# A change to a kernel

A Trainium2 kernel in raw Bass. Each change is traced through the code before it is run; then its result is given, and at the end why.

## The inputs

From the reference program:

~~~python
kernel_name = 'mk_xattn_ffn_d1_seqx_r4_08d96b'
~~~

The reference program's inputs, by name, type and shape:

~~~text
x: float32 [16, 256, 256]
ctx_1024: float32 [16, 256, 256]
L0_xattn_w_q: float32 [256, 256]
L0_xattn_w_k: float32 [256, 256]
L0_xattn_w_v: float32 [256, 256]
L0_xattn_w_o: float32 [256, 256]
L0_ffn_q_node_w: float32 [15, 256]
L0_ffn_q_node_b: float32 [15]
L0_ffn_q_w1: float32 [16, 256, 64]
L0_ffn_q_b1: float32 [16, 64]
L0_ffn_q_w2: float32 [16, 64, 256]
L0_ffn_q_b2: float32 [16, 256]
L0_ffn_k_node_w: float32 [15, 256]
L0_ffn_k_node_b: float32 [15]
L0_ffn_k_w1: float32 [16, 256, 64]
L0_ffn_k_b1: float32 [16, 64]
L0_ffn_k_w2: float32 [16, 64, 256]
L0_ffn_k_b2: float32 [16, 256]
L0_ffn_v_node_w: float32 [15, 256]
L0_ffn_v_node_b: float32 [15]
L0_ffn_v_w1: float32 [16, 256, 64]
L0_ffn_v_b1: float32 [16, 64]
L0_ffn_v_w2: float32 [16, 64, 256]
L0_ffn_v_b2: float32 [16, 256]
~~~

## The kernel

This version passes the check below. Parts that the changes do not touch are left out, as marked.

~~~python
from contextlib import ExitStack
import concourse.bass as bass
import numpy as np
from concourse import mybir
FP, BF, FR, I32 = mybir.dt.float32, mybir.dt.bfloat16, mybir.dt.float32r, mybir.dt.int32
ALU, ACT, AX = mybir.AluOpType, mybir.ActivationFunctionType, mybir.AxisListType
P = 128
NB, S, D = 16, 256, 256
T = S // P
C = D // P
NH = 16
DK = D // NH
HQ = 32 // DK
PARTS = 4
KS = PARTS * DK
TREES, LEAVES, NODES, HID = 3, 16, 15, 64
TL = TREES * LEAVES
RUN = P
NTOK = NB * S
BLOCKS = (NTOK - LEAVES) // RUN + LEAVES
BLOCKS += -BLOCKS % 8
ROWS = BLOCKS * RUN
EPS = 1e-5
WIDE = 3
Q_FACTOR = (2.0 ** 126, 2.0 ** 80, 2.0 ** 34), (2.0 ** -12, 2.0 ** -58, 2.0 ** -104)
K_FACTOR = (-2.0 ** -103, -2.0 ** -57, -2.0 ** -11), (-2.0 ** 35, -2.0 ** 81, -2.0 ** 127)
KN = KS + (P + WIDE - 1) // WIDE
KM = KN + 2
SC = DK ** -0.5
SC2 = D ** -0.5
PAIRS = NH // 2
STACKS = 4
QP, KP = 3, 2
UNLOADS = 16 * (QP + KP)
LAG = 3
RING = 3
SLOTS = 0, 1, 2, 4, 5, 6
NAL = 25
PIECES = 4
FIRST = 8
U = 4
UP = 8
KB = 13
XB = 8
QB = XB // 2
AHEAD = 2
TABLE2 = 3, 7
PAIRB = BLOCKS // 2
QUADB = BLOCKS // 4
W2, B1 = C * HID, C * HID + D
WROW = B1 + 1
def build(nc, x, ctxT, wqT, wkT, wvT, woT, nodeT, nodeb, leafw1, leafw2, out):
    ctx = ExitStack()
    scope = ExitStack()
    with ctx:
        def sb(name, shape, dt=FP, at=ctx):
            return at.enter_context(nc.sbuf_tensor(name, shape, dt))
        def sem(name):
            return ctx.enter_context(nc.semaphore(name))
        def sems(name, n=2):
            return [sem(f"{name}{i}") for i in range(n)]
        xs_dram = [nc.dram_tensor(f"xs_dram{t}", [ROWS, D], FP, kind="Internal").ap() for t in range(TREES)]
        parts_dram = [nc.dram_tensor(f"parts_dram{i}", [2, C, QP, P, S], FP, kind="Internal").ap() for i in range(2)]
        ys_dram = [nc.dram_tensor(f"ys_dram{t}", [ROWS, D], FP, kind="Internal").ap() for t in range(TREES)]
        x1_dram = nc.dram_tensor("x1_dram", [NTOK, D], FP, kind="Internal").ap()
        ident = sb("ident", [P, P])
# ... lines 67 to 71 left out
        wl0 = sb("wl0", [P, LEAVES, WROW])
# ... lines 73 to 78 left out
        smask, lidx, npg, npsum, first, moved, delta, dstep, inside0, inside1, owner, owned = (
            sb(n, [P, TL]) for n in ("smask", "lidx", "npg", "npsum", "first", "moved", "delta", "dstep",
                                     "inside0", "inside1", "owner", "owned"))
# ... lines 82 to 89 left out
        pairs = [ctx.enter_context(nc.psum_tensor(f"banks{i}", [P, 2, 512], FP)) for i in range(4)]
        banks = [pairs[i // 2][:, i % 2, :] for i in range(8)]
        def at(name, shape, dt=FP):
            return sb(name, shape, dt, scope)
# ... lines 94 to 124 left out
        g2 = at("g2", [P, T * TREES, NODES, 2])
        l2, l3 = at("l2", [P, T * TREES, 4]), at("l3", [P, T * TREES, 8])
        oh = [at(f"oh{i}", [P, T * TREES * LEAVES], BF) for i in range(2)]
        xn2s = [at(f"xn2s{i}", [P, T, D]) for i in range(RING)]
        b2raw, zero = at("b2raw", [P, TREES, D]), at("zero", [P, 3 * D])
        scope.close()
        tables = sb("tables", [P, 2 * LEAVES * WROW])
        wl = [wl0[:]] + [tables[:, t * LEAVES * WROW:(t + 1) * LEAVES * WROW].rearrange("p (l n) -> p l n", l=LEAVES)
                         for t in range(2)]
        wb1 = [sb(f"wb1{i}", [P, 2, W2]) for i in range(UP)]
        wb2 = [sb(f"wb2{i}", [P, WROW - W2]) for i in range(UP)]
        xb = [sb(f"xb{i}", [P, 4, D]) for i in range(QB)]
        xbT = [sb(f"xbT{i}", [P, C, 4, P]) for i in range(2)]
        hT = [sb(f"hT{i}", [P, 2, P]) for i in range(2)]
        yb = [sb(f"yb{i}", [P, 4, D]) for i in range(QB)]
        q_all, k_all = (sb(n, [P, NB, T * D]) for n in ("q_all", "k_all"))
        carved = [0]
        def carve(n, *shape):
            first = carved[0]
            carved[0] += n
            assert carved[0] <= 2 * LEAVES * WROW
            part = tables[:, first:first + n]
            return part.rearrange("p (t d) -> p t d", t=shape[0]) if shape else part
        vr = [carve(T * D, T) for _ in range(U)]
        qT, kT = ([carve(C * S) for _ in range(2)] for _ in "qk")
        pr = [carve(T * S, T) for _ in range(2)]
        prT = [carve(T * S, T) for _ in range(2)]
        m2, mb2, sum2, rsum2 = ([carve(T) for _ in range(2)] for _ in range(4))
# ... lines 153 to 177 left out
        (xbT_ps, xbT_sb, h_ps, h_sb, y_ps, y_sb, w_cp, b2_zero, b2_in, b2_hi, b2_lo, b2_sb, pmod_sb, sel_sb2) = (
            sem(n) for n in ("xbT_ps xbT_sb h_ps h_sb y_ps y_sb w_cp b2_zero b2_in b2_hi b2_lo b2_sb pmod_sb "
                             "sel_sb2").split())
        xb_in, y_out = sems("xb_in", QB), sems("y_out", QB)
        xb_first = sem("xb_first")
        q_in, k_in, k_late = sem("q_in"), sem("k_in"), sems("k_late", NB - KB)
# ... lines 184 to 188 left out
        def ge(eng, semaphore, value):
            if not isinstance(value, int) or value > 0:
                eng.wait_ge(semaphore, value)
        def apart(eng):
            eng.sem_inc(passed)
        def pipeline(step):
            for b in range(NB + 3):
                step(b, b // 2, b % 2)
        def zero_from(b):
            return 3 * (b + 2) if b <= 4 else 18 + 2 * (b - 4)
        def by_page(ap):
            return ap.rearrange("(s g) d -> s g d", g=BLOCKS)
        def al(m, k):
            return NAL * m + k
        def scattered(eng, tree, m):
            eng.wait_ge(scat[tree][m % RING], 16 * T * (m // RING + 1))
        def lag(b):
            return LAG + 1 if b < NB - 1 else LAG
        def st_banks(b, p):
            return S_BANKS if PAIRS * b + p >= PAIRS * (NB - 2) + 5 and p % 2 == 1 else ST_BANKS
        def has(b, k):
            return 0 <= b + k < NB
        def upto(b, k):
            return min(b + k + 1, NB)
        def ge_edge(eng, semaphore, b, k):
            ge(eng, semaphore, upto(b, k))
        NCONST = 3
        WARM, FILL, FILL_K, FILL_X = 36, 6, 24, 8
        IDLE = 14, 24, 30, 8, 16, 70, 24
        NALC = 11
        S_BANKS, ST_BANKS, W_BANKS, G6, G7 = pairs[0], pairs[1], banks[4:6], banks[6], banks[7]
        block = ctx.enter_context(nc.Block())
        @block.sync
        def _(sp):
            def load_x(b, s):
                ge(sp, xn_done, T * (b - 1))
                sp.dma_start(xt[s][:], x[bass.ds(b * S, S), :].rearrange("(t p) d -> p t d", p=P)).then_inc(x_in[s], 16)
            def load_c(b, s):
                ge(sp, v_ps, b - 1)
                sp.dma_start(ct[s][:], ctxT[bass.ds(b * D, D), :].rearrange("(c p) k -> p c k", p=P)).then_inc(c_in[s], 16)
            def load_xr(b, s):
                ge(sp, x1_sb, b - 1)
                sp.dma_start(xr[s][:], x[bass.ds(b * S, S), :].rearrange("(t p) d -> p t d", p=P)).then_inc(xr_in[s], 16)
            def landed(n):
                return 16 * STACKS * n
            def unload(b, n, s, m):
                hi, lo, hi_sem, lo_sem = ((q_hi, q_lo, qh_sb, ql_sb), (k_hi, k_lo, kh_sb, kl_sb))[m]
                if m == 0:
                    for r in range(4):
                        ge(sp, stacked[r][s], landed(n))
                sp.wait_ge(hi_sem, b + 1)
                sp.wait_ge(lo_sem, b + 1)
                for r, part in enumerate((hi, lo, hi) if m == 0 else (hi, lo)):
                    sp.dma_start(parts_dram[s][m, :, r].rearrange("c p k -> p c k"), part[s][:].bitcast(FP)).then_inc(unloaded[s], 16)
            def stack(b, s, r, ms=(0, 1)):
                ge(sp, st_ps, PAIRS * (b - 2) + 2 * r + 2)
                c, par = r // HQ, r % HQ
                hs = slice(4 * r, 4 * r + 4)
                for m, full in enumerate((q4, k4)):
                    src = parts_dram[s][m, c].rearrange("r (d e n) k -> e (r d) (n k)", e=HQ, n=4)[par]
                    if m in ms:
                        for x in range(2):
                            first = x * DK if m == 0 else 0
                            sp.dma_start(full[s][2 * DK * x:2 * DK * (x + 1), hs, :].bitcast(FP).rearrange("p h k -> p (h k)"),
                                         src[first:first + 2 * DK, :]).then_inc(stacked[r][s], 16)
            def zero_pages(b):
                k = 3 if b <= 3 else 2
                done = zeroed_first if b <= 3 else zeroed[b % 2]
                for tree in range(TREES):
                    sp.dma_start(by_page(xs_dram[tree])[:, zero_from(b):zero_from(b + 1), :],
                                 zero[:, 0:k * D].rearrange("p (r d) -> p r d", d=D)).then_inc(done, 16)
            def zero_after(b):
                sp.wait_ge(zeroed[b % 2], 16 * TREES * ((b - 4) // 2))
                zero_pages(b)
            def load_table(t, k):
                ls = slice(k * LEAVES // PIECES, (k + 1) * LEAVES // PIECES)
                sp.dma_start(wl[t][:, ls, 0:W2], leafw1[t, :, ls, :]).then_inc(wt_late[t], 16)
                for half in (0, HID):
                    sp.dma_start(wl[t][half:half + HID, ls, W2:WROW], leafw2[t, 0:HID, ls, :]).then_inc(wt_late[t], 16)
            def first_weights(k):
                ls = slice(k * LEAVES // FIRST, (k + 1) * LEAVES // FIRST)
                sp.dma_start(wl0[:, ls, 0:W2], leafw1[0, :, ls, :]).then_inc(wt_late[0], 16)
                for half in (0, HID):
                    sp.dma_start(wl0[half:half + HID, ls, W2:WROW], leafw2[0, 0:HID, ls, :]).then_inc(wt_late[0], 16)
                if k == 0:
                    sp.wait_ge(b2_zero, 1)
                    for row in range(0, P, 32):
                        sp.dma_start(b2raw[row:row + LEAVES, :, :],
                                     leafw2[:, HID, :, 0:D].rearrange("t l d -> l t d")).then_inc(b2_in, 16)
            def step(b, n, u):
                if b == NB - 1:
# ... lines 280 to 352 left out
            def quad_rows(ap, q):
                return by_page(ap)[:, 4 * q:4 * q + 4, :]
            def load_quad(q):
                ge(sp, xbT_ps, q - QB + 1)
                rows = quad_rows(xs_dram[q // QUADB], q % QUADB)
                if q == 0:
                    sp.dma_start(xb[0][:, 0:2, :], rows[:, 0:2, :]).then_inc(xb_first, 16)
                    sp.dma_start(xb[0][:, 2:4, :], rows[:, 2:4, :]).then_inc(xb_in[0], 16)
                else:
                    sp.dma_start(xb[q % QB][:], rows).then_inc(xb_in[q % QB], 16)
            def store_quad(q):
                sp.wait_ge(y_sb, q + 1)
                sp.dma_start(quad_rows(ys_dram[q // QUADB], q % QUADB), yb[q % QB][:]).then_inc(y_out[q % QB], 16)
            sp.wait_ge(zeroed[0], 16 * TREES * 8)
            sp.wait_ge(zeroed[1], 16 * TREES * 7)
# ... lines 368 to 382 left out
            def rows(ap, b):
                return ap[bass.ds(b * S, S), :].rearrange("(t p) d -> p t d", p=P)
            def load_x1r(i, u):
                b = i * U + u
                ge(sp, res_sb, T * (b - U + 1))
                sp.dma_start(x1r[u][:], rows(x1_dram, b)).then_inc(x1r_in[u], 16)
            def store_final(i, u):
                b = i * U + u
                sp.wait_ge(res_sb, T * (b + 1))
                sp.dma_start(rows(out, b), res[u][:]).then_inc(r_out[u], 16)
# ... lines 393 to 404 left out
        def _(pe):
            mm = nc.tensor.matmul
            def project(ps, w, actT):
                for o in range(C):
                    for c in range(C):
                        last = mm(ps[:, o * S:o * S + S], w[:, c, o * P:o * P + P], actT(c),
                                  start=(c == 0), stop=(c == C - 1))
                return last
            def scores(b, n, u, j):
                if j % 2 == 0:
                    pe.wait_ge(stacked[j // 2][1 - u], 16 * STACKS * (n + 1 + u))
                if j == 0 and b == 0:
                    pe.wait_ge(k_rows[1], 1)
                    pe.wait_ge(q_rows[1], 1)
                ge(pe, max_sb, PAIRS * (b + 1) + j)
                for e in range(2):
                    t, ps, q, k = 2 * j + e, S_BANKS[:, e, :], q4[1 - u], k4[1 - u]
                    mm(ps[:, 0:S], q[0:KN, t, P:S], k[0:KN, t, :], start=True, stop=True)
                    last = mm(ps[:, S:S + P], q[0:KN, t, 0:P], k[0:KN, t, 0:P], start=True, stop=True)
                last.then_inc(s_ps, 1)
            def scores_T(b, u, p):
                if p == 0:
                    pe.wait_ge(m_row, 32 * (b + 1))
                turn = PAIRS * b + p
                ge(pe, exp_sb, turn if turn < PAIRS * (NB - 2) + 5 else turn - 1)
                for e in range(2):
                    t, ps, q, k = 2 * p + e, st_banks(b, p)[:, e, :], q4[u], k4[u]
                    mm(ps[:, 0:S], k[0:KM, t, 0:P], q[0:KM, t, :], start=True, stop=True)
                    last = mm(ps[:, S:S + P], k[0:KM, t, P:S], q[0:KM, t, P:S], start=True, stop=True)
                last.then_inc(st_ps, 1)
# ... lines 435 to 449 left out
            def rows_of(b, par):
                pe.wait_ge(nd_sb, HQ * (b - 1) + par + 1)
                for t in range(T):
                    for c in range(C):
                        last = nc.tensor.transpose(W_BANKS[par][:, (t * C + c) * P:(t * C + c) * P + P],
                                                   nd[par][:, c * S + t * P:c * S + t * P + P], ident[:])
                last.then_inc(ndT_ps, 1)
            def rank(b, u):
                pe.wait_ge(oh_sb, b - 2)
                ge(pe, ml_sb, upto(b, 0))
                o = oh[1 - u]
                mm(G6[:, 128:128 + TL], trib[:], o[:, 0:TL], start=True, stop=True)
                mm(G6[:, 192:192 + TL], trib[:], o[:, TL:2 * TL], start=True, stop=False)
                mm(G6[:, 192:192 + TL], onesb[:], o[:, 0:TL], start=False, stop=True)
                mm(G6[:, 256:256 + TL], onesb[:], o[:, 0:TL], start=True, stop=False)
                mm(G6[:, 256:256 + TL], onesb[:], o[:, TL:2 * TL], start=False, stop=True
                   ).then_inc(rank_ps, 1)
            def maxima_T(b, u):
                pe.wait_ge(max_sb, PAIRS * (b + 1))
                ge(pe, xnT_sb, upto(b, 2))
                ge_edge(pe, sc_sb, b, -3)
                for t in range(T):
                    last = nc.tensor.transpose(G6[0:NH, t * P:t * P + P], mneg[u][:, t, :], ident[:])
                last.then_inc(mT_ps, 1)
            def warm(n):
                for _ in range(n):
                    mm(S_BANKS[:, 0, 0:P], onesb[:], onesb[:], start=True, stop=True)
# ... lines 477 to 592 left out
            def transpose_in(b):
                pe.wait_ge(xn_done, T * (b + 1))
                ge(pe, xnT_sb, b)
                for t in range(T):
                    for c in range(C):
                        last = nc.tensor.transpose(G6[:, c * S + t * P:c * S + t * P + P],
                                                   xn[b % 2][:, t, c * P:c * P + P], ident[:])
                last.then_inc(xnT_ps, 1)
# ... lines 601 to 637 left out
            pe.wait_ge(leafdiag_sb, TREES)
            pe.wait_ge(x1_sb, NB)
            mm(G7[:, 0:TREES * BLOCKS], onesb[:], leafdiag[:].rearrange("p r b -> p (r b)"),
               start=True, stop=True).then_inc(leaf_ps, 1)
            warm(IDLE[6])
            Q = TREES * QUADB
            def block_T(q):
                w = q % QB
                if q == 0:
                    pe.wait_ge(xb_first, 16)
                else:
                    pe.wait_ge(xb_in[w], 16 * (q // QB + 1))
                ge(pe, xbT_sb, q)
                for m in range(4):
                    if q == 0 and m == 2:
                        pe.wait_ge(xb_in[0], 16)
                    for c in range(C):
                        last = nc.tensor.transpose(banks[c][:, m * P:m * P + P], xb[w][:, m, c * P:c * P + P], ident[:])
                last.then_inc(xbT_ps, 1)
            def block_h(q):
                pe.wait_ge(xbT_sb, q + 1)
                pe.wait_ge(w_cp, 8 * (q + 1))
                ge(pe, h_sb, 2 * (q - 1))
                for r in range(2):
                    for c in range(C):
                        for e in range(2):
                            last = mm(banks[2 + q % 2][e * HID:(e + 1) * HID, r * P:r * P + P],
                                      wb1[(2 * q + r) % UP][:, e, c * HID:c * HID + HID], xbT[q % 2][:, c, 2 * e + r, :],
                                      start=(c == 0), stop=(c == C - 1))
                last.then_inc(h_ps, 1)
            def block_out(q):
                pe.wait_ge(h_sb, 2 * (q + 1))
                ge(pe, y_sb, q - 1)
                if q == 0:
                    pe.wait_ge(b2_sb, 2 * TREES)
                    pe.wait_ge(sel_sb2, 1)
                for r in range(2):
                    for e in range(2):
                        half = slice(e * HID, (e + 1) * HID)
                        mm(pairs[2 + q % 2][:, e, r * D:r * D + D], hT[q % 2][half, r, :],
                           wb2[(2 * q + r) % UP][half, 0:D], start=True, stop=False)
                    for e in range(2):
                        half, page = slice(e * HID, (e + 1) * HID), 4 * q + 2 * e + r
                        last = mm(pairs[2 + q % 2][:, e, r * D:r * D + D], sel[half, page:page + 1].to_broadcast([HID, P]),
                                  b2t[half, q // QUADB, :], start=False, stop=True)
                last.then_inc(y_ps, 1)
            block_T(0)
            block_T(1)
            block_h(0)
            for q in range(Q):
                if q + 2 < Q:
                    block_T(q + 2)
                if q + 1 < Q:
                    block_h(q + 1)
                block_out(q)
            pe.wait_ge(y_sb, Q)
            def transposes(i, u):
                b = i * U + u
                if b == 0:
                    pe.wait_ge(q_in, 16 * NB * T)
                    pe.wait_ge(k_in, 16 * KB * T)
                if b >= KB:
                    pe.wait_ge(k_late[b - KB], 16 * T)
                for ps, src, done, free in ((banks[0], q_all, tq_ps, qT_sb), (banks[1], k_all, tk_ps, kT_sb)):
                    ge(pe, free, b)
                    for t in range(T):
                        for c in range(C):
                            last = nc.tensor.transpose(ps[:, c * S + t * P:c * S + t * P + P],
                                                       src[:, b, t * D + c * P:t * D + c * P + P], ident[:])
                    last.then_inc(done, 1)
            def scores(i, u):
                b, w = i * U + u, u % 2
                pe.wait_ge(qT_sb, b + 1)
                pe.wait_ge(kT_sb, b + 1)
                ge(pe, e2_sb, T * (b - 1))
                for t in range(T):
                    for c in range(C):
                        last = mm(banks[2 + w][:, t * S:t * S + S], qT[w][:, c * S + t * P:c * S + t * P + P],
                                  kT[w][:, c * S:c * S + S], start=(c == 0), stop=(c == C - 1))
                last.then_inc(s2_ps, 1)
            def probs_T(i, u):
                b, w = i * U + u, u % 2
                pe.wait_ge(e2_sb, T * (b + 1))
                ge(pe, pT_sb, b - 1)
                for qt in range(T):
                    for kt in range(T):
                        last = nc.tensor.transpose(banks[4 + w][:, kt * S + qt * P:kt * S + qt * P + P],
                                                   pr[w][:, qt, kt * P:kt * P + P], ident[:])
                last.then_inc(pT_ps, 1)
            def values(i, u):
                b, w = i * U + u, u % 2
                pe.wait_ge(pT_sb, b + 1)
                pe.wait_ge(v_in[u], 32 * (i + 1))
                ge(pe, res_sb, T * (b - 1))
                for t in range(T):
                    for kt in range(T):
                        last = mm(banks[6 + w][:, t * D:t * D + D], prT[w][:, kt, t * P:t * P + P], vr[u][:, kt, :],
                                  start=(kt == 0), stop=(kt == T - 1))
                last.then_inc(o_ps, 1)
            def finals(i, more):
                for u in range(U):
                    if u + 2 < U or more:
                        transposes(i + (u + 2) // U, (u + 2) % U)
                    probs_T(i, u)
                    if u + 1 < U or more:
                        scores(i + (u + 1) // U, (u + 1) % U)
                    values(i, u)
# ... lines 745 to 752 left out
        def _(act):
            def exps(b, p):
                act.wait_ge(st_ps, PAIRS * b + p + 1)
                if p % 2 == 0:
                    ge(act, pv_ps, 4 * (b - 1) + p // 2 + 1)
                nc.scalar.activation(pt[:, 2 * p:2 * p + 2, :], st_banks(b, p)[:, :, 0:S + P], ACT.Exp,
                                     scale=SC).then_inc(exp_sb, 1)
            def weighed(b, par):
                act.wait_ge(pv_ps, 4 * (b - 1) + 3 + par)
                ge(act, ndT_ps, HQ * (b - 2) + par + 1)
                nc.scalar.copy(nd[par][:], W_BANKS[par][:]).then_inc(nd_sb, 1)
            def step(b, n, u):
                for j in range(PAIRS):
                    if j == 0 and has(b, -1) and b < NB:
                        exps(b - 1, 4)
                    if j == 0 and has(b, 2):
                        act.wait_ge(xnT_ps, b + 3)
                        ge(act, q_ps, b + 2)
                        nc.scalar.copy(xnT[:], G6[:]).then_inc(xnT_sb, 1)
                    if j == 2 and has(b, 2):
                        act.wait_ge(q_ps, b + 3)
                        ge(act, unloaded[u], UNLOADS * (n + 1))
                        nc.scalar.copy(q_hi[u][:].rearrange("p c k -> p (c k)"), G7[:]).then_inc(qh_sb, 1)
                    if j == 3 and has(b, -1):
                        weighed(b, 0)
                    if j == 7 and has(b, -1):
                        act.wait_ge(aT_ps, b)
                        ge(act, wo_ps, b - 1)
                        nc.scalar.copy(aT[:], W_BANKS[1][:]).then_inc(aT_sb, 1)
                    if j == 4 and has(b, 2):
                        act.wait_ge(k_ps, b + 3)
                        nc.scalar.copy(k_hi[u][:].rearrange("p c k -> p (c k)"), G7[:]).then_inc(kh_sb, 1)
                    if j == 5 and has(b, -1):
                        weighed(b, 1)
                    if j == 5 and has(b, -2):
                        act.wait_ge(xn2T_ps, b - 1)
                        ge(act, node_ps, b - 2)
                        nc.scalar.copy(xn2T[:], G6[:]).then_inc(xn2T_sb, 1)
                    if j == 6 and has(b, 1):
                        act.wait_ge(v_ps, b + 2)
# ... lines 793 to 809 left out
            for dst, src, landed in ((wk, wkT, wk_in), (wq, wqT, wq_in), (wv, wvT, weights), (wo, woT, weights)):
                act.dma_start(dst[:], src.rearrange("(c p) n -> p c n", p=P)).then_inc(landed, 16)
            act.dma_start(ndT[:], nodeT.rearrange("(c p) n -> p c n", p=P)).then_inc(weights, 16)
            for t in range(T):
                act.dma_start(ndb[:, t, :], nodeb.to_broadcast([P, TREES * NODES])).then_inc(weights, 16)
            def high(part, ps, ready, count, done):
                act.wait_ge(ready, count)
                nc.scalar.copy(part[:].rearrange("p c k -> p (c k)"), ps[:]).then_inc(done, 1)
            def ramp():
                act.wait_ge(k_factor, 8)
# ... lines 820 to 822 left out
                act.wait_ge(xnT_ps, 1)
                nc.scalar.copy(xnT[:], G6[:]).then_inc(xnT_sb, 1)
                high(q_hi[0], G7, q_ps, 1, qh_sb)
                high(k_hi[1], W_BANKS[1], k_ps, 2, kh_sb)
                act.wait_ge(xnT_ps, 2)
                nc.scalar.copy(xnT[:], G6[:]).then_inc(xnT_sb, 1)
                high(q_hi[1], G7, q_ps, 2, qh_sb)
                act.wait_ge(vp_ones, 2)
                act.wait_ge(v_ps, 1)
                nc.scalar.copy(vp[0][:].rearrange("p t h c -> p (t h) c")[:, :, 0:DK],
                               G7[:].rearrange("p (m c) -> p m c", c=DK)).then_inc(v_sb, 1)
            ramp()
            pipeline(step)
            def copy_xT(q):
                act.wait_ge(xbT_ps, q + 1)
                ge(act, h_ps, q - 1)
                nc.scalar.copy(xbT[q % 2][:].rearrange("p c m k -> p c (m k)"), pairs[0][:]).then_inc(xbT_sb, 1)
            def relu(q):
                act.wait_ge(h_ps, q + 1)
                ge(act, y_ps, q - 1)
                for r in range(2):
                    nc.scalar.activation(hT[q % 2][:, r, :], banks[2 + q % 2][:, r * P:r * P + P], ACT.Relu,
                                         bias=wb2[(2 * q + r) % UP][:, D:D + 1]).then_inc(h_sb, 1)
            def copy_y(q):
                act.wait_ge(y_ps, q + 1)
                ge(act, y_out[q % QB], 16 * (q // QB))
                nc.scalar.copy(yb[q % QB][:].rearrange("p (e r) d -> p e (r d)", e=2), pairs[2 + q % 2][:]).then_inc(y_sb, 1)
            Q = TREES * QUADB
            copy_xT(0)
            copy_xT(1)
            relu(0)
            for q in range(Q):
                if q + 2 < Q:
                    copy_xT(q + 2)
                if q + 1 < Q:
                    relu(q + 1)
                copy_y(q)
            def copy_qT(i, u):
                b = i * U + u
                act.wait_ge(tq_ps, b + 1)
                ge(act, s2_ps, b - 1)
                nc.scalar.copy(qT[u % 2][:], banks[0][:]).then_inc(qT_sb, 1)
            def exps(i, u):
                b, w = i * U + u, u % 2
                act.wait_ge(mb2_sb, b + 1)
                ge(act, pT_ps, b - 1)
                ge(act, rs2_sb, b - 1)
                for t in range(T):
                    nc.scalar.activation(pr[w][:, t, :], banks[2 + w][:, t * S:t * S + S], ACT.Exp, scale=SC2,
                                         bias=mb2[w][:, t:t + 1], accum_out=sum2[w][:, t:t + 1]).then_inc(e2_sb, 1)
            def finals(i, more):
                for u in range(U):
                    if u + 2 < U or more:
                        copy_qT(i + (u + 2) // U, (u + 2) % U)
                    if u + 1 < U or more:
                        exps(i + (u + 1) // U, (u + 1) % U)
# ... lines 879 to 886 left out
        def _(v):
            def norm_in(b, n, s):
                v.wait_ge(x_in[s], 16 * (n + 1))
                for t in range(T):
                    nc.vector.bn_stats(st1[:, t, :], xt[s][:, t, :]).then_inc(stats1, 1)
                v.wait_ge(stats1, T * (b + 1))
                ge(v, rstd1, b)
                apart(v)
                for t in range(T):
                    nc.vector.bn_aggr(mv1[:, t, :], st1[:, t, :]).then_inc(aggr1, 1)
            def norm_out(b, s):
                v.wait_ge(rstd1, b + 1)
                ge(v, xnT_ps, b - 1)
                for t in range(T):
                    nc.vector.tensor_scalar(xn[s][:, t, :], xt[s][:, t, :], mv1[:, t, 0:1], rs1[:, t:t + 1],
                                            ALU.subtract, ALU.mult).then_inc(xn_done, 1)
            def divide(b, par):
                v.wait_ge(ndT_ps, HQ * (b - 1) + par + 1)
                heads = W_BANKS[par][:].rearrange("p (m c) -> p m c", c=32)
                nc.vector.reciprocal(rden[par][:], heads[:, :, DK]).then_inc(rden_sb, 1)
                v.wait_ge(rden_sb, HQ * (b - 1) + par + 1)
                ge(v, aT_ps, b - 1)
                nc.vector.tensor_tensor(arow[:].rearrange("p t (c e g k) -> p (t c) e g k", c=C, e=HQ, g=4)[:, :, par],
                                        heads.rearrange("p (x g) c -> p x g c", g=4)[:, :, :, 0:DK],
                                        rden[par][:].rearrange("p (x g) -> p x g", g=4).unsqueeze(3).to_broadcast(
                                            [P, T * C, 4, DK]),
                                        ALU.mult).then_inc(a_sb, 1)
            def low_part(b, u, hi, lo, hi_sem, lo_sem):
                v.wait_ge(hi_sem, b + 3)
                nc.vector.tensor_tensor(lo[u][:].rearrange("p c k -> p (c k)"), G7[:],
                                        hi[u][:].bitcast(FP).rearrange("p c k -> p (c k)"),
                                        ALU.subtract).then_inc(lo_sem, 1)
            def residual(b, n, u):
                v.wait_ge(wo_ps, b - 1)
                v.wait_ge(xr_in[u], 16 * n)
                ge(v, x1_out[u], 16 * (n - 1))
                ge(v, xn2_sb, T * (b - 2))
                nc.vector.tensor_tensor(x1[u][:].rearrange("p t d -> p (t d)"), G7[:],
                                        xr[u][:].rearrange("p t d -> p (t d)"), ALU.add).then_inc(x1_sb, 1)
            def max_rows(b):
                v.wait_ge(mT_ps, b + 1)
                ge(v, m_row, 32 * b)
                nc.vector.tensor_copy(m_hi[0:NH, :], G6[0:NH, 0:S]).then_inc(mh_sb, 1)
                v.wait_ge(mh_sb, b + 1)
                nc.vector.tensor_tensor(m_lo[0:NH, :], G6[0:NH, 0:S], m_hi[0:NH, :].bitcast(FP), ALU.subtract).then_inc(ml_sb, 1)
            def residual_stats(b, u):
                v.wait_ge(x1_sb, b - 1)
                for t in range(T):
                    nc.vector.bn_stats(st2[:, t, :], x1[u][:, t, :]).then_inc(stats2, 1)
                v.wait_ge(stats2, T * (b - 1))
                ge(v, rstd2, b - 2)
                apart(v)
                for t in range(T):
                    nc.vector.bn_aggr(mv2[:, t, :], st2[:, t, :]).then_inc(aggr2, 1)
# ... lines 941 to 994 left out
            def output_bias(t):
                if t == 0:
                    v.wait_ge(b2_in, 16 * 4)
                    v.wait_ge(v_ps, NB)
                    nc.vector.tensor_scalar(pmod_i[:], pgno_i[:], 5, None, ALU.logical_shift_right).then_inc(pmod_sb, 1)
                    v.wait_ge(pmod_sb, 1)
                    nc.vector.scalar_tensor_tensor(pmod[:], pmod_i[:], -32.0, pgno[:], ALU.mult, ALU.add).then_inc(pmod_sb, 1)
# ... lines 1002 to 1008 left out
            def tree(b, n, u):
# ... lines 1010 to 1013 left out
                scr = sc[:].rearrange("p t (r m) -> p (t r) m", m=NODES)
                nc.vector.tensor_scalar(g2[:, :, :, 1], scr, 0.0, None, ALU.is_ge).then_inc(g_step, 1)
                nc.vector.tensor_scalar(g2[:, :, :, 0], scr, 0.0, None, ALU.is_lt).then_inc(g_step, 1)
                v.wait_ge(g_step, 2 * (b - 1))
                R = T * TREES
                src = g2[:, :, 0, :]
                for lvl, (dst, done) in enumerate(((l2[:], lvl2), (l3[:], lvl3),
# ... lines 1021 to 1026 left out
                    nc.vector.tensor_tensor(dst.rearrange("p r (m e) -> p r m e", e=2),
                                            src.unsqueeze(3).to_broadcast([P, R, m, 2]),
                                            g2[:, :, m - 1:2 * m - 1, :], ALU.mult).then_inc(done, 1)
                    if done is not oh_sb:
                        v.wait_ge(done, b - 1)
                    src = dst
            def allocate(m, j):
                s = m % 2
                tt, ts, stt = nc.vector.tensor_tensor, nc.vector.tensor_scalar, nc.vector.scalar_tensor_tensor
                def by_half(tile):
                    return tile[:].unsqueeze(1).to_broadcast([P, T, TL])
# ... lines 1038 to 1095 left out
            def low(hi, lo, ps, hi_sem, count, lo_sem):
                v.wait_ge(hi_sem, count)
                nc.vector.tensor_tensor(lo[:].rearrange("p c k -> p (c k)"), ps[:],
                                        hi[:].bitcast(FP).rearrange("p c k -> p (c k)"), ALU.subtract).then_inc(lo_sem, 1)
            def first_maxima(j):
                v.wait_ge(s_ps, j + 1)
                two = ST_BANKS if j % 2 else S_BANKS
                for t, cols in ((1, slice(0, S)), (0, slice(S, S + P))):
                    last = nc.vector.tensor_reduce(mneg[0][:, t, 2 * j:2 * j + 2], two[:, :, cols],
                                                   axis=AX.X, op=ALU.max, negate=True)
                last.then_inc(max_sb, 1)
# ... lines 1107 to 1137 left out
            v.wait_ge(pmod_sb, 2)
            nc.vector.tensor_scalar(sel[:], G7[:, 0:TREES * BLOCKS], pmod[:, 0:1], None, ALU.is_equal).then_inc(sel_sb2, 1)
            v.wait_ge(leaves, 1)
            def take_weights(tree, i, u):
                q, r = u // 2, u % 2
                if u == 0:
                    v.load(leaf_of, blockleaf[0:1, bass.ds(2 * XB * i, 2 * XB)])
                if r == 0:
                    ge(v, y_ps, i * QB + q - UP // 2 + 1)
                for e in range(2):
                    half, page = slice(e * HID, (e + 1) * HID), 4 * q + 2 * e + r
                    leaf = v.snap(leaf_of[page], min_val=0, max_val=LEAVES - 1)
                    here = wl[tree][:, bass.ds(leaf, 1), :].rearrange("p o n -> p (o n)")
                    nc.vector.tensor_copy(wb1[u % UP][:, e, :], here[:, 0:W2]).then_inc(w_cp, 1)
                    nc.vector.tensor_copy(wb2[u % UP][half, :], here[half, W2:WROW]).then_inc(w_cp, 1)
            leaf_of = [v.alloc_register(f"leaf_of{n}") for n in range(2 * XB)]
            K = PAIRB // XB
            for tree in range(TREES):
                v.wait_ge(wt_late[tree], 48 * (FIRST if tree == 0 else PIECES))
                for u in range(XB):
                    take_weights(tree, tree * K, u)
# ... lines 1159 to 1161 left out
            def copy_kT(i, u):
                b = i * U + u
                v.wait_ge(tk_ps, b + 1)
                ge(v, s2_ps, b - 1)
                nc.vector.tensor_copy(kT[u % 2][:], banks[1][:]).then_inc(kT_sb, 1)
            def maxima(i, u):
                b, w = i * U + u, u % 2
                v.wait_ge(s2_ps, b + 1)
                nc.vector.tensor_reduce(m2[w][:], banks[2 + w][:].rearrange("p (t k) -> p t k", t=T), axis=AX.X,
                                        op=ALU.max, negate=True).then_inc(m2_sb, 1)
                v.wait_ge(m2_sb, b + 1)
                ge(v, e2_sb, T * (b - 1))
                nc.vector.tensor_scalar(mb2[w][:], m2[w][:], SC2, None, ALU.mult).then_inc(mb2_sb, 1)
            def copy_pT(i, u):
                b, w = i * U + u, u % 2
                v.wait_ge(pT_ps, b + 1)
                ge(v, o_ps, b - 1)
                nc.vector.tensor_copy(prT[w][:].rearrange("p t k -> p (t k)"), banks[4 + w][:]).then_inc(pT_sb, 1)
                nc.vector.reciprocal(rsum2[w][:], sum2[w][:]).then_inc(rs2_sb, 1)
            def finish(i, u):
                b, w = i * U + u, u % 2
                v.wait_ge(rs2_sb, b + 1)
                v.wait_ge(o_ps, b + 1)
                v.wait_ge(x1r_in[u], 16 * (i + 1))
                ge(v, r_out[u], 16 * i)
                for t in range(T):
                    nc.vector.scalar_tensor_tensor(res[u][:, t, :], banks[6 + w][:, t * D:t * D + D],
                                                   rsum2[w][:, t:t + 1], x1r[u][:, t, :],
                                                   ALU.mult, ALU.add).then_inc(res_sb, 1)
            def finals(i, more):
                for u in range(U):
                    if u + 2 < U or more:
                        copy_kT(i + (u + 2) // U, (u + 2) % U)
                    copy_pT(i, u)
                    if u + 1 < U or more:
                        maxima(i + (u + 1) // U, (u + 1) % U)
                    finish(i, u)
# ... lines 1199 to 1206 left out
        def _(gp):
            pool = nc.gpsimd
            pool.memset(ident[:], 0.0).then_inc(ident_ok, 1)
            pool.memset(onesb[:], 1.0).then_inc(ones_ok, 1)
            pool.memset(mhalf[:], -0.5).then_inc(ident_ok, 1)
# ... lines 1212 to 1215 left out
            def half(ap, h):
                return ap[:, h * P:h * P + P]
# ... lines 1218 to 1233 left out
            def factors_q():
                pool.memset(qw, 0.0).then_inc(q_factor, 1)
                for i in range(WIDE):
                    gp.wait_ge(q_factor, 1 + 2 * i)
                    for h in range(T):
                        pool.affine_select(out=half(qw, h), in_=half(qw, h), compare_op=ALU.not_equal, fill=Q_FACTOR[h][i],
                                           base=WIDE * KS - i, pattern=[[1, P]], channel_multiplier=-WIDE
                                           ).then_inc(q_factor, 1)
            factors_k()
            def late_consts():
                for tile, value in ((cnt[0], 0.0), (pages[0], 0), (ends[0], 0.0), (shift[0], 0.0), (owner, 0.0), (smask, 1.0)):
                    pool.memset(tile[:], value).then_inc(alloc_const, 1)
                pool.iota(pgno_i[:], pattern=[[0, 1]], base=0, channel_multiplier=1).then_inc(alloc_const, 1)
                pool.iota(lidx_i[:], pattern=[[0, TREES], [1, LEAVES]], base=0, channel_multiplier=0).then_inc(alloc_const, 1)
                gp.wait_ge(alloc_const, 8)
                pool.memset(smask[:].rearrange("p (r l) -> p r l", l=LEAVES)[:, :, 0:1], 0.0).then_inc(alloc_const, 1)
                pool.tensor_copy(pgno[:], pgno_i[:]).then_inc(alloc_const, 1)
                pool.tensor_copy(lidx[:], lidx_i[:]).then_inc(alloc_const, 1)
                gp.wait_ge(alloc_const, 11)
                pool.memset(b2raw[:], 0.0).then_inc(b2_zero, 1)
                gp.wait_ge(b2_zero, 1)
            def rsqrt(b, aggr, mv, ve, var_sem, rs, rstd_sem, prev_read):
                gp.wait_ge(aggr, T * (b + 1))
                ge(gp, *prev_read)
                apart(gp)
                pool.tensor_scalar(ve[:], mv[:, :, 1], EPS, None, ALU.add).then_inc(var_sem, 1)
                gp.wait_ge(var_sem, b + 1)
                pool.tensor_tensor(rs[:], ve[:], mhalf[:], ALU.pow).then_inc(rstd_sem, 1)
            def scatter(m, tree, ts=range(T)):
                if m == 0:
                    gp.wait_ge(zeroed_first, 16 * TREES * 6)
                else:
                    gp.wait_ge(zeroed[(m + 3) % 2], 16 * TREES * ((m + 1) // 2))
                gp.wait_ge(alloc, al(m, NAL))
                for t in ts:
                    k = (m * T + t) * TREES + tree
                    gp.indirect_dma_start(xs_dram[tree], bass.IndirectOffsetOnAxis(ap=place[:, k:k + 1], axis=0),
                                          xn2s[m % RING][:, t, :], None).then_inc(scat[tree][m % RING], 16)
            def step(b, n, u):
                for j in range(PAIRS):
                    if j in SLOTS and has(b, -4) and b < NB - 1:
                        gp.wait_ge(exp_sb, PAIRS * (b - 1) + j + (LAG + 2 if j < LAG else LAG + 1))
                        scatter(b - 4, SLOTS.index(j) // T, (SLOTS.index(j) % T,))
                    if j == 1 and has(b, -2):
# ... lines 1278 to 1288 left out
            LAST_SCATTERS = (((NB - 4, 2), (NB - 3, 0)),
# ... lines 1290 to 1307 left out
                gp.wait_ge(k_factor, 8)
                pool.tensor_copy(k4[1][KS:P, :, :], kf.unsqueeze(1).to_broadcast([P - KS, NH, S])
                                 ).then_inc(k_rows[1], 1)
                pool.tensor_copy(q4[1][KS:P, :, :], qf.unsqueeze(1).to_broadcast([P - KS, NH, S])
                                 ).then_inc(q_rows[1], 1)
                gp.wait_ge(k_rows[1], 1)
                gp.wait_ge(q_rows[1], 1)
                late_consts()
            ramp()
            pipeline(step)
            for s in range(2):
                gp.wait_ge(x1_out[s], 16 * (NB // 2))
            def gather_row(tree, t, rows_all, done):
                m = t * TREES + tree
                gp.indirect_dma_start(rows_all[:, t // T, (t % T) * D:(t % T) * D + D], None, ys_dram[tree],
                                      bass.IndirectOffsetOnAxis(ap=place[:, m:m + 1], axis=0)).then_inc(done, 16)
            for tree, rows_all, done, count in ((0, q_all, q_in, NB * T), (1, k_all, k_in, KB * T)):
                for s in range(QB):
                    gp.wait_ge(y_out[s], 16 * (tree + 1) * QUADB // QB)
                for t in range(count):
                    gp.wait_ge(y_ps, (tree + 1) * QUADB + t * (QUADB - 2) // count)
                    gather_row(tree, t, rows_all, done)
            for s in range(QB):
                gp.wait_ge(y_out[s], 16 * TREES * QUADB // QB)
            def gather(i, u):
                b = i * U + u
                ge(gp, o_ps, b - U + 1)
                gp.wait_ge(tq_ps, b + 1)
                ge(gp, v_in[u], 32 * i)
                for t in range(T):
                    m = (b * T + t) * TREES + TREES - 1
                    gp.indirect_dma_start(vr[u][:, t, :], None, ys_dram[TREES - 1],
                                          bass.IndirectOffsetOnAxis(ap=place[:, m:m + 1], axis=0)
                                          ).then_inc(v_in[u], 16)
            for i in range(NB // U):
                for u in range(U):
                    gather(i, u)
                    b = i * U + u - U
                    if 0 <= b < NB - KB:
                        for t in range(T):
                            gather_row(1, (KB + b) * T + t, k_all, k_late[b])
def kernel(**a):
    import concourse.bacc as bacc
    from concourse.bass_utils import run_bass_kernel_spmd as run
    a = {k: np.asarray(v) for k, v in a.items()}
    n = {k: a[f"L0_xattn_{k}"] for k in ("w_q", "w_k", "w_v", "w_o")}
    f = {k: np.stack([a[f"L0_ffn_{t}_{k}"] for t in "qkv"]) for k in ("node_w", "node_b", "w1", "b1", "w2", "b2")}
    leafw1 = f["w1"].reshape(TREES, LEAVES, C, P, HID).transpose(0, 3, 1, 2, 4).reshape(TREES, P, LEAVES, C * HID)
    leafw2 = np.zeros((TREES, HID + 1, LEAVES, D + 1), np.float32)
    leafw2[:, 0:HID, :, 0:D] = f["w2"].transpose(0, 2, 1, 3)
    leafw2[:, HID, :, 0:D] = f["b2"]
    leafw2[:, 0:HID, :, D] = f["b1"].transpose(0, 2, 1)
    def by_dim(w):
        return w.reshape(D, C, NH // C, DK).transpose(0, 1, 3, 2).reshape(D, D)
    arrays = {
        "x": a["x"].reshape(NTOK, D),
        "ctxT": a["ctx_1024"].transpose(0, 2, 1).reshape(NB * D, S),
        "wqT": by_dim(n["w_q"].T), "wkT": by_dim(n["w_k"].T), "wvT": n["w_v"].T, "woT": n["w_o"].T,
        "nodeT": f["node_w"].reshape(TREES * NODES, D).T,
        "nodeb": f["node_b"].reshape(1, TREES * NODES),
        "leafw1": leafw1, "leafw2": leafw2,
    }
    arrays = {k: np.ascontiguousarray(v) for k, v in arrays.items()}
    nc = bacc.Bacc("TRN2", target_bir_lowering=False, num_devices=1)
    args = {k: nc.dram_tensor(k, v.shape, mybir.dt.from_np(v.dtype), kind="ExternalInput").ap()
            for k, v in arrays.items()}
    out = nc.dram_tensor("out", (NTOK, D), FP, kind="ExternalOutput").ap()
    build(nc, **args, out=out)
    r = run(nc, [arrays], core_ids=[0])
    return r.results[0]["out"].reshape(NB, S, D)
~~~

## The check

Each version is built for the chip and then run in the instruction-level simulator with its race detector on. The run must end, and the outputs must be finite and agree with the reference within bounds. A version can fail by a data race, a semaphore race, a deadlock, NaN or inf, wrong values, a read of memory that it has not written, or a refusal by the build. The simulator fills memory that was never written with NaN and refuses most reads of bytes that still belong to an earlier tile. The race detector takes semaphore waits and drains, with what follows from them, as order. Queue order serves between TensorE's matmuls and transposes, except in the row-tile case below; on another engine it does not order a compute instruction's write after an earlier compute instruction's read, whatever the distance. It also counts as data races, when nothing orders them, two engines on one PSUM bank and 32-partition quadrant, reads included; two matmuls from different row tiles of one tiling mode into one bank and quadrant; and two Pool instructions in which different Q7 cores both read or both write the same 16 partitions, the cores being counted from each operand's start partition. A wait on an engine's compute instruction covers its earlier compute instructions. Most reads of SBUF or PSUM bytes last written under another tensor's name are refused, padding included.

## Change 1, to the kernel above

~~~diff
--- before.py
+++ after.py
@@ -43,6 +43,8 @@
 KB = 13
 XB = 8
 QB = XB // 2
+XT = 4
+Q_IN_WL0 = 12
 AHEAD = 2
 TABLE2 = 3, 7
 PAIRB = BLOCKS // 2
@@ -134,10 +136,16 @@
         wb1 = [sb(f"wb1{i}", [P, 2, W2]) for i in range(UP)]
         wb2 = [sb(f"wb2{i}", [P, WROW - W2]) for i in range(UP)]
         xb = [sb(f"xb{i}", [P, 4, D]) for i in range(QB)]
-        xbT = [sb(f"xbT{i}", [P, C, 4, P]) for i in range(2)]
+        xbT = [sb(f"xbT{i}", [P, 4, C, P]) for i in range(XT)]
         hT = [sb(f"hT{i}", [P, 2, P]) for i in range(2)]
         yb = [sb(f"yb{i}", [P, 4, D]) for i in range(QB)]
-        q_all, k_all = (sb(n, [P, NB, T * D]) for n in ("q_all", "k_all"))
+        k_all = sb("k_all", [P, NB, T * D])
+        q_rest = sb("q_rest", [P, NB - Q_IN_WL0, T * D])
+        wl0_flat = wl0[:].rearrange("p l n -> p (l n)")
+        def q_rows_of(b):
+            return wl0_flat[:, b * T * D:(b + 1) * T * D] if b < Q_IN_WL0 else q_rest[:, b - Q_IN_WL0, :]
+        def k_rows_of(b):
+            return k_all[:, b, :]
         carved = [0]
         def carve(n, *shape):
             first = carved[0]
@@ -217,6 +225,7 @@
         IDLE = 14, 24, 30, 8, 16, 70, 24
         NALC = 11
         S_BANKS, ST_BANKS, W_BANKS, G6, G7 = pairs[0], pairs[1], banks[4:6], banks[6], banks[7]
+        H_BANK = banks[3]
         block = ctx.enter_context(nc.Block())
         @block.sync
         def _(sp):
@@ -647,22 +656,27 @@
                     pe.wait_ge(xb_first, 16)
                 else:
                     pe.wait_ge(xb_in[w], 16 * (q // QB + 1))
-                ge(pe, xbT_sb, q)
+                ge(pe, xbT_sb, q - 1)
                 for m in range(4):
                     if q == 0 and m == 2:
                         pe.wait_ge(xb_in[0], 16)
+                    if q % 2 == 1 and m == 2:
+                        ge(pe, h_sb, 4 if q == 3 else 2 * (q - 3))
                     for c in range(C):
-                        last = nc.tensor.transpose(banks[c][:, m * P:m * P + P], xb[w][:, m, c * P:c * P + P], ident[:])
+                        first = (m % 2) * D + c * P
+                        last = nc.tensor.transpose(pairs[q % 2][:, m // 2, first:first + P], xb[w][:, m, c * P:c * P + P],
+                                                   ident[:])
                 last.then_inc(xbT_ps, 1)
             def block_h(q):
-                pe.wait_ge(xbT_sb, q + 1)
+                pe.wait_ge(xbT_sb, 2 if q < 2 else min(q - q % 2 + 4, Q))
                 pe.wait_ge(w_cp, 8 * (q + 1))
                 ge(pe, h_sb, 2 * (q - 1))
                 for r in range(2):
+                    first = (q % 2) * D + r * P
                     for c in range(C):
                         for e in range(2):
-                            last = mm(banks[2 + q % 2][e * HID:(e + 1) * HID, r * P:r * P + P],
-                                      wb1[(2 * q + r) % UP][:, e, c * HID:c * HID + HID], xbT[q % 2][:, c, 2 * e + r, :],
+                            last = mm(H_BANK[e * HID:(e + 1) * HID, first:first + P],
+                                      wb1[(2 * q + r) % UP][:, e, c * HID:c * HID + HID], xbT[q % XT][:, 2 * e + r, c, :],
                                       start=(c == 0), stop=(c == C - 1))
                 last.then_inc(h_ps, 1)
             def block_out(q):
@@ -681,15 +695,17 @@
                         last = mm(pairs[2 + q % 2][:, e, r * D:r * D + D], sel[half, page:page + 1].to_broadcast([HID, P]),
                                   b2t[half, q // QUADB, :], start=False, stop=True)
                 last.then_inc(y_ps, 1)
-            block_T(0)
-            block_T(1)
-            block_h(0)
-            for q in range(Q):
-                if q + 2 < Q:
-                    block_T(q + 2)
-                if q + 1 < Q:
-                    block_h(q + 1)
-                block_out(q)
+            def both(part, first):
+                for q in (first, first + 1):
+                    if q < Q:
+                        part(q)
+            both(block_T, 0)
+            both(block_h, 0)
+            both(block_T, 2)
+            for q in range(0, Q, 2):
+                both(block_T, q + 4)
+                both(block_out, q)
+                both(block_h, q + 2)
             pe.wait_ge(y_sb, Q)
             def transposes(i, u):
                 b = i * U + u
@@ -698,12 +714,12 @@
                     pe.wait_ge(k_in, 16 * KB * T)
                 if b >= KB:
                     pe.wait_ge(k_late[b - KB], 16 * T)
-                for ps, src, done, free in ((banks[0], q_all, tq_ps, qT_sb), (banks[1], k_all, tk_ps, kT_sb)):
+                for ps, src, done, free in ((banks[0], q_rows_of(b), tq_ps, qT_sb), (banks[1], k_rows_of(b), tk_ps, kT_sb)):
                     ge(pe, free, b)
                     for t in range(T):
                         for c in range(C):
                             last = nc.tensor.transpose(ps[:, c * S + t * P:c * S + t * P + P],
-                                                       src[:, b, t * D + c * P:t * D + c * P + P], ident[:])
+                                                       src[:, t * D + c * P:t * D + c * P + P], ident[:])
                     last.then_inc(done, 1)
             def scores(i, u):
                 b, w = i * U + u, u % 2
@@ -835,28 +851,31 @@
             pipeline(step)
             def copy_xT(q):
                 act.wait_ge(xbT_ps, q + 1)
-                ge(act, h_ps, q - 1)
-                nc.scalar.copy(xbT[q % 2][:].rearrange("p c m k -> p c (m k)"), pairs[0][:]).then_inc(xbT_sb, 1)
+                ge(act, h_ps, q - XT + 1)
+                nc.scalar.copy(xbT[q % XT][:].rearrange("p (a m) c k -> p a (m c k)", a=2), pairs[q % 2][:]).then_inc(xbT_sb, 1)
             def relu(q):
-                act.wait_ge(h_ps, q + 1)
+                act.wait_ge(h_ps, q - q % 2 + 2)
                 ge(act, y_ps, q - 1)
                 for r in range(2):
-                    nc.scalar.activation(hT[q % 2][:, r, :], banks[2 + q % 2][:, r * P:r * P + P], ACT.Relu,
+                    first = (q % 2) * D + r * P
+                    nc.scalar.activation(hT[q % 2][:, r, :], H_BANK[:, first:first + P], ACT.Relu,
                                          bias=wb2[(2 * q + r) % UP][:, D:D + 1]).then_inc(h_sb, 1)
             def copy_y(q):
                 act.wait_ge(y_ps, q + 1)
                 ge(act, y_out[q % QB], 16 * (q // QB))
                 nc.scalar.copy(yb[q % QB][:].rearrange("p (e r) d -> p e (r d)", e=2), pairs[2 + q % 2][:]).then_inc(y_sb, 1)
             Q = TREES * QUADB
-            copy_xT(0)
-            copy_xT(1)
-            relu(0)
-            for q in range(Q):
-                if q + 2 < Q:
-                    copy_xT(q + 2)
-                if q + 1 < Q:
-                    relu(q + 1)
-                copy_y(q)
+            def both(part, first):
+                for q in (first, first + 1):
+                    if q < Q:
+                        part(q)
+            both(copy_xT, 0)
+            both(relu, 0)
+            both(copy_xT, 2)
+            for q in range(0, Q, 2):
+                both(copy_xT, q + 4)
+                both(copy_y, q)
+                both(relu, q + 2)
             def copy_qT(i, u):
                 b = i * U + u
                 act.wait_ge(tq_ps, b + 1)
@@ -1317,16 +1336,16 @@
             pipeline(step)
             for s in range(2):
                 gp.wait_ge(x1_out[s], 16 * (NB // 2))
-            def gather_row(tree, t, rows_all, done):
+            def gather_row(tree, t, rows_of_batch, done):
                 m = t * TREES + tree
-                gp.indirect_dma_start(rows_all[:, t // T, (t % T) * D:(t % T) * D + D], None, ys_dram[tree],
+                gp.indirect_dma_start(rows_of_batch(t // T)[:, (t % T) * D:(t % T) * D + D], None, ys_dram[tree],
                                       bass.IndirectOffsetOnAxis(ap=place[:, m:m + 1], axis=0)).then_inc(done, 16)
-            for tree, rows_all, done, count in ((0, q_all, q_in, NB * T), (1, k_all, k_in, KB * T)):
+            for tree, rows_of_batch, done, count in ((0, q_rows_of, q_in, NB * T), (1, k_rows_of, k_in, KB * T)):
                 for s in range(QB):
                     gp.wait_ge(y_out[s], 16 * (tree + 1) * QUADB // QB)
                 for t in range(count):
                     gp.wait_ge(y_ps, (tree + 1) * QUADB + t * (QUADB - 2) // count)
-                    gather_row(tree, t, rows_all, done)
+                    gather_row(tree, t, rows_of_batch, done)
             for s in range(QB):
                 gp.wait_ge(y_out[s], 16 * TREES * QUADB // QB)
             def gather(i, u):
@@ -1345,7 +1364,7 @@
                     b = i * U + u - U
                     if 0 <= b < NB - KB:
                         for t in range(T):
-                            gather_row(1, (KB + b) * T + t, k_all, k_late[b])
+                            gather_row(1, (KB + b) * T + t, k_rows_of, k_late[b])
 def kernel(**a):
     import concourse.bacc as bacc
     from concourse.bass_utils import run_bass_kernel_spmd as run
~~~

### Trace

**1. The hunks.**
- Constants: `XT = 4`, `Q_IN_WL0 = 12`.
- SBUF: `xbT` becomes four slots of `[P, 4, C, P]`. `q_all` goes; batches 0–11 of q live in `wl0`, batches 12–15 in `q_rest`.
- `H_BANK = banks[3]`.
- `block_T`: writes `pairs[q % 2]`, waits on `xbT_sb` and `h_sb`.
- `block_h`: writes `H_BANK`, new `xbT_sb` wait, new `xbT` index.
- PE issue order goes in pairs of quads.
- `transposes`: reads `q_rows_of(b)` and `k_rows_of(b)`.
- `copy_xT`, `relu` and the ACT order follow.
- `gather_row` writes through the two helpers.

**2. Numbers.** BLOCKS = 31 + 16 = 47, padded to 48; QUADB = 12, Q = 36, QB = 4, WROW = 385. `banks[3]` is `pairs[1][:, 1]`, so odd `block_T` at m = 2, 3 writes the same bank as `block_h`.
PE: T0 T1 h0 h1 T2 T3, then T4 T5 out0 out1 h2 h3, then T6 T7 out2 out3 h4 h5.
ACT: x0 x1 relu0 relu1 x2 x3, then x4 x5 y0 y1 relu2 relu3, then x6 x7 y2 y3 relu4 relu5.
After x(q), `xbT_sb` = q+1; after relu(q), `h_sb` = 2(q+1).

**3. Bank 3, early and middle trips.** The Trainium skill, "PSUM — Partial Sum Buffer", states that two engines on one bank and quadrant collide even at disjoint columns. Does each hand-over have a wait?
- h0, h1 after x1's read: `xbT_sb >= 2`.
- relu0 reads columns 0–255 while h1 could write 256–511: `act.wait_ge(h_ps, q - q % 2 + 2)` gives 2, so h1 is complete.
- T3 at m = 2 after relu1: `h_sb >= 4`.
- T5 after x3: `ge(pe, xbT_sb, q - 1)` gives 4.
- h2, h3 after x5: min(2 + 4, 36) = 6.
- relu2, relu3: `h_ps >= 4`.
- T7 at m = 2 after relu3: 2·(7−3) = 8.
- Middle trip: h18 waits for 22 (x21), and T23 waits for `h_sb >= 40` (relu19).

The bank alternates T, x, h, relu with a semaphore at every step.

**4. Bank 3, last trips.** T35 waits `h_sb >= 64` (relu31). h32 waits `xbT_sb >= 36`. h34 is clipped to 36, and its own `h_sb >= 66` covers only relu32. Can h34 write while relu33 reads? In trip q = 32 PE issues out32, out33, h34, h35, and out33 opens with `pe.wait_ge(h_sb, 2 * (q + 1))` = 68, which is relu33. That wait stands ahead of h34. Afterwards `pe.wait_ge(y_sb, Q)` is y35, later on ACT than relu35 and x35, so banks 0–3 are free for the finals.

**5. Banks 0–2.** Even T(q) rewrites `pairs[0]` after `xbT_sb >= q-1`, which is x(q−2), its last reader; bank 2 likewise for odd q. T1 now writes the old `ST_BANKS` with no `xbT_sb` wait. PE has passed `pe.wait_ge(x1_sb, NB)`, the last residual, which follows `wo_ps`, `aT_sb` and so an ACT copy of the last batch's attention output. That output needs every `exps` read of those banks first.

**6. Accumulation in `H_BANK`.** The loop is r, c, e. Half e covers partitions 0–63 or 64–127, which are separate quadrants. Group r = 0 stops at c = 1 before r = 1 starts. The `start` of h(q+1) clears bits of the bank, not data, and h(q) has no open group. K is 128 rows, so no row tiles meet.

**7. Layout.** T writes `pairs[:, m // 2, (m % 2)*256 + c*128]`, filling all 2×512 columns. The copy's `"p (a m) c k -> p a (m c k)"` sends these to `xbT[:, m, c, :]`, and `block_h` reads `[:, 2*e + r, c, :]`: the same page and chunk as before. relu uses the same `first = (q % 2)*D + r*P` as `block_h`, at most 384 + 128 = 512.

**8. SBUF slots.** x(q) overwrites `xbT[q % 4]` after `h_ps >= q-3`, which is h(q−4): x4 needs 1, x35 needs 32. `hT[q % 2]` is rewritten after `y_ps >= q-1`, which is out(q−2). `take_weights` for quad g waits `y_ps >= g-3`; out(g−4) itself waited for relu(g−4), the bias reader.

**9. q rows in `wl0`.** 12 × 512 = 6144 ≤ 16 × 385 = 6160 elements, all fp32. Can a gather overwrite weights still to be read? Tree 0 serves quads 0–11. The first gather waits `y_ps >= 12 + 0`, which is out11. Out11 waited `h_sb >= 24`, relu11 waited `h_ps >= 12`, and h11 waited `w_cp >= 96`, the last DVE copy from `wl[0]`. Trees 1 and 2 read `tables`. All 32 gathers write 256 columns each under the names `wl0` or `q_rest`, and PE reads after `q_in >= 512`. `q_rest` indices run 0–3. The destination keeps dim 0 as partitions with a contiguous run, a plain SBUF target for the Pool-queue DMA.

**10. Space and aliasing.** `xbT` grows 8 KiB, q shrinks from 32 to 8 KiB: 16 KiB less. `hT` and `yb` move 8 KiB up over the released scope and `k_all` moves down. Their first writes follow x0, hence the first `xb` load, and all are written before being read. Which scope tensors lie beneath is left out.

**11. Cycles among PE, ACT, DVE.** x4 and x5 need h0, h1, already issued. Out0 needs relu0. h2 needs x5 and `w_cp >= 24` (no `y_ps` wait for g ≤ 3). h4 and h5 need `y_ps >= 1, 2`, given by out0 and out1. T7 needs relu3, which needs h3 and out1, both earlier on PE. relu3 sits behind y1, which needs out1 and no store. Out2 needs `y_sb >= 1`. Every wait points backwards.

**12. The sync queue.** T4 and T5 now precede out0, so `load_quad(5)` must be issued before `store_quad(0)`, which waits `y_sb >= 1`; in general load(q+5) before store(q) for even q. The old order needed only load(q+2). `load_quad(5)` waits `xbT_ps >= 2` (T1), so its own wait permits this. The lines that interleave the two calls (368 to 382) are left out.

**13. Weighing.** The printed lines show no unordered access, stale read or illegal operand. The riskiest new access is the shared `H_BANK`, closed by the `h_sb` wait at m = 2, by `min(q - q % 2 + 4, Q)`, and in the tail by out33's wait for 68. Next comes the gather into `wl0`, closed by `y_ps >= 12`. The open risk is a deadlock through the unprinted load and store order of step 12. The version is expected to pass.

Verdict before the run: it passes the check (chance of passing: 70 in 100).

### Result

The version passed the check. It also gave the right result on a Trainium2 chip.

## Why change 1 passed

A near version failed with a data race:

~~~text
PsumBankConflict: PSUM bank conflict (core 0): Activation READ(banks1) and the earlier PE WRITE(banks1) both use PSUM bank 3, partitions 0-31, and nothing orders them: the earlier instruction is PE instruction #2586 and engine Activation is only synchronized with PE instructions through #2579.
Prior Instruction I-4585 :  PE Matmult out=[dt.float32@banks1_set+896:[[1024, 64], [1, 128]]] in=[dt.float32@xbT1_set+384:[[1024, 128], [1, 128]], dt.float32@wb13_set+64:[[256, 128], [1, 64]]] start_tensor_calc=False stop_tensor_calc=True tile_size=(128, 64) tile_position=(0, 0) 
[cut]
~~~

From that version to this one:

~~~diff
--- before.py
+++ after.py
@@ -855,5 +855,5 @@
                 nc.scalar.copy(xbT[q % XT][:].rearrange("p (a m) c k -> p a (m c k)", a=2), pairs[q % 2][:]).then_inc(xbT_sb, 1)
             def relu(q):
-                act.wait_ge(h_ps, q + 1)
+                act.wait_ge(h_ps, q - q % 2 + 2)
                 ge(act, y_ps, q - 1)
                 for r in range(2):
~~~

The tight spot is `H_BANK = banks[3]`. Two quads now share that bank, even `q` in columns 0–255 and odd `q` in 256–511, and PE issues them back to back through `both(block_h, ...)`. The deciding rule comes from the Trainium skill, "PSUM — Partial Sum Buffer": two engines on one bank and quadrant collide even at disjoint columns. The message applies the same rule.

The line that keeps it right is `act.wait_ge(h_ps, q - q % 2 + 2)` in `relu`. For q = 0 it asks for 2, so both `block_h` of the pair have finished before ScalarE reads.

The near version waited for `q + 1`, which is 1. Its message names a matmul with output `banks1_set+896`: 512 + 384, so bank 3 at column 384 = D + P, an odd quad with r = 1. The operands `xbT1_set+384` and `wb13_set+64` fit q = 1, r = 1, c = 1, e = 0, the seventh of eight matmuls. That agrees with #2586 standing seven after #2579. The reader is likely `relu(0)`. Before the change `q + 1` sufficed, because `banks[2 + q % 2]` gave neighbouring quads different banks.

The other hand-overs back to PE are closed by `ge(pe, xbT_sb, q - 1)` (T5 after x3), by the `h_sb` wait at `m == 2`, by `min(q - q % 2 + 4, Q)` and by the `h_sb` wait in `block_out`. The near version on a chip: not run.

The trace in hindsight. Step 3 decided it: it asked whether relu0 could read while h1 wrote and closed this with `q - q % 2 + 2` = 2, the very line the near version lacks. Only step 3's closing summary is inexact: the bank does not always alternate T, x, h, relu. At the start T5 and x5 follow T3 and x3 directly, and at the end h34 follows relu33, as the waits listed in steps 3 and 4 show. Step 13 named `H_BANK` as the riskiest access but left this wait out of its list of closing lines.

Steps 5, 10 and 12 rested on left-out lines: the chain from `wo_ps` back to the last `exps`, the scope tensors beneath `hT`, `yb` and `k_all`, and the interleaving of `load_quad` with `store_quad`. The pass settles these for this build: no deadlock on the sync queue, no race on the old `ST_BANKS`, no refused read.

To carry over. When two tiles that had separate PSUM banks are packed into column halves of one bank, recompute each reader's wait so that it covers every matmul issued into that bank and quadrant before the read, not only those of its own half.
